# A change to a kernel

A Trainium2 kernel in raw Bass. Each change is traced through the code before it is run; then its result is given, and at the end why.

## The inputs

The reference program's inputs, by name, type and shape:

~~~text
x: float32 [8, 256, 128]
ctx_1024: float32 [8, 512, 128]
mask_SxS2_bk1: bool [256, 512]
L0_attn_Wq: float32 [128, 128]
L0_attn_bq: float32 [128]
L0_attn_Wk: float32 [128, 128]
L0_attn_bk: float32 [128]
L0_attn_Wv: float32 [128, 128]
L0_attn_bv: float32 [128]
L0_attn_Wo: float32 [128, 128]
L0_attn_bo: float32 [128]
L0_xattn_q_w: float32 [128, 128]
L0_xattn_q_b: float32 [128]
L0_xattn_k_w: float32 [128, 128]
L0_xattn_k_b: float32 [128]
L0_xattn_v_w: float32 [128, 128]
L0_xattn_v_b: float32 [128]
L0_xattn_o_w: float32 [128, 128]
L0_xattn_o_b: float32 [128]
L0_ffn_Wg: float32 [128, 8]
L0_ffn_bg: float32 [8]
L0_ffn_We: float32 [8, 128, 128]
L0_ffn_be: float32 [8, 128]
L1_attn_w_in: float32 [384, 128]
L1_attn_b_in: float32 [384]
L1_attn_w_out: float32 [128, 128]
L1_attn_b_out: float32 [128]
L1_xattn_Wq: float32 [128, 128]
L1_xattn_Wk: float32 [128, 128]
L1_xattn_Wv: float32 [128, 128]
L1_xattn_Wo: float32 [128, 128]
L1_xattn_lambda_param: float32 []
L1_xattn_ln1_g: float32 [128]
L1_xattn_ln1_b: float32 [128]
L1_xattn_ln2_g: float32 [128]
L1_xattn_ln2_b: float32 [128]
L1_xattn_ffn_w1: float32 [128, 512]
L1_xattn_ffn_b1: float32 [512]
L1_xattn_ffn_w2: float32 [512, 128]
L1_xattn_ffn_b2: float32 [128]
L1_ffn_w_up: float32 [512, 128]
L1_ffn_w_down: float32 [128, 512]
~~~

## The kernel

This version passes the check below. Parts that the changes do not touch are left out, as marked.

~~~python
# ... lines 1 to 5 stand in the diff
F32 = mybir.dt.float32
BF16 = mybir.dt.bfloat16
U8 = mybir.dt.uint8
ALU = mybir.AluOpType
ACT = mybir.ActivationFunctionType
AX = mybir.AxisListType
P = 128
B, S, D, SK = 8, 256, 128, 512
TQ, TK = S // P, SK // P
NE, FF = 8, 512
FC = FF // P
PARTS = 3
Q_OF = (0, 0, 0, 1, 2, 1)
K_OF = (1, 2, 0, 0, 0, 1)
NPROD = len(Q_OF)
NEG_MAX = -1.0e30
NEG_EXP = -3.0e38
LN_EPS, DEN_EPS, RMS_EPS = 1e-5, 1e-6, 1e-8
VW = 32
# ... lines 25 to 27 left out
KEYS = (S, SK, S, SK)
GROUPS = tuple(h // 4 for h in HEADS)
# ... lines 30 to 32 left out
V_AT = ((8, 17), (8, 17), (8, 17), (0,))
PROBS, QUAD, AHEAD = 8, 4, 2
MAX_ROWS = 4 * PARTS
HALF_ROWS = NPROD * 8
WIDE_ROWS = 64 + HALF_ROWS
LANES, SLOTS, WIDES, OUTS, OB, QN, MROWS = 3, 3, 2, 3, 1, 3, 4
CHAIN_OF = ("to0", "to1", "to2", "to3", "end")
PHASE_OF = {"to0": 0, "to1": 1, "to2": 2, "to3": 3}
ENGINES = ("pe", "act", "dve", "pool", "sp")
SEEN = 0.15
MAX_PE, MAX_DVE = (0, 0.23, 0.22, 0.23), (0, 0.68, 0.72, 0.62)
# ... lines 44 to 50 stand in the diff
            ("pe", "projected", 0.5, ("scaled kept",)), ("dve", "updated", 0.45, ("projected", "biased"))]
def norm_steps(n, before):
    return [("dve", "stats" + n, 0.8, before), ("pool", "root" + n, 1.6, ("stats" + n,)), ("act", "rows" + n, 0.8, ("root" + n,)),
            ("pe", "turned" + n, 0.28, ("rows" + n,)), ("act", "turned kept" + n, 0.35, ("turned" + n,))]
def take_steps(p):
    norm = norm_steps("", () if p == 0 else ("updated",) if p != 2 else ("expert 3 kept",))
    early = p in (1, 3)
    steps = norm + [("pe", "q", 0.45 if early else 0.9, ("turned kept",)),
# ... lines 59 to 80 left out
END_STEPS = [("dve", "stats 1", 1.4, ("updated",)), ("pool", "root 1", 1.0, ("stats 1",)), ("dve", "rows 1", 0.6, ("root 1",)),
# ... lines 82 to 88 left out
             ("pe", "down", 1.9, ("gelu",)), ("pe", "squares", 1.8, ("square",)), ("dve", "square sums", 0.2, ("squares", "down")),
             ("pool", "root 4", 1.7, ("square sums",)), ("dve", "last", 0.6, ("root 4",)), ("sp", "out", 0.6, ("last",))]
STEPS = {"to0": take_steps(0), "to1": CTX_STEPS + finish_steps(0) + take_steps(1), "to2": finish_steps(1) + EXPERT_STEPS + take_steps(2),
# ... lines 92 to 98 stand in the diff
    b: int
    slot: int = -1
# ... lines 101 to 121 left out
class Event:
    kind: str
    core: object = None
    g: int = 0
    i: int = 0
    n: int = 0
    run: object = None
    made: float = 0.0
    turn: int = 0
    first: bool = False
# ... lines 132 to 138 stand in the diff
    todo = [("to0", b, 0.0, None) for b in range(B)]
    slot_free, wide_free, out_free, query_free = [0.0] * SLOTS, [0.0] * WIDES, [0.0] * OUTS, [0.0] * QN
    query_of, query_before = {}, {}
    query_run = [None] * QN
    stacked, max_cores, exp_cores = [], [], []
# ... lines 144 to 150 left out
    max_core = exp_core = None
    exp_next = 0
    done = 0
# ... lines 154 to 157 left out
    def chain_ready(run, step, t):
        _, name, _, needs = step
        last = run.last
        if any(run.at.get(n, never) > t for n in needs):
            return False
        if name in FIRST_OF_BUFFERS and last and last.spread > t:
# ... lines 164 to 179 stand in the diff
    at_step = {e: [0] * LANES for e in ENGINES}
    t = 0.0
    while done < B:
# ... lines 183 to 189 stand in the diff
                    name, b, _, old = c
                    run = Run(name, b, l, old=old, last=by_lane[l][-1] if by_lane[l] else None)
                    if name != "end":
# ... lines 193 to 207 stand in the diff
            if free[e] > t:
                continue
            found = []
            for l in range(LANES):
                while at_run[e][l] < len(by_lane[l]) and at_step[e][l] == len(of[by_lane[l][at_run[e][l]].name][e]):
                    at_run[e][l] += 1
                    at_step[e][l] = 0
                if at_run[e][l] < len(by_lane[l]):
# ... lines 216 to 222 stand in the diff
                if bank and turn_queue and turn_queue[0].core.nm[turn_queue[0].g] <= t:
                    found.append((RANK["turn"], 0, "turn", None, turn_queue[0]))
                elif bank and max_core and max_core.maxima < MAX_UNITS[max_core.p] * GROUPS[max_core.p]:
# ... lines 226 to 243 left out
            if e == "dve" and max_queue:
                x = max_queue[0]
                if x.made <= t and (x.kind == "max" or turn_of[x] < MROWS or row_landed[turn_of[x] - MROWS] <= t):
                    found.append((RANK["max"], 0, "max", None, x))
            if e == "pool" and nm_queue and nm_queue[0].core.last_max[nm_queue[0].g] <= t:
# ... lines 249 to 254 stand in the diff
            if kind == "chain":
                _, name, us, _ = what
                at_step[e][run.lane] += 1
                order[e].append((t, Event(name, run=run)))
                end = t + us
# ... lines 260 to 287 left out
            elif kind in ("max", "turn") and e == "pe":
                if kind == "turn":
                    ev = turn_queue.pop(0)
                    us = TURN_PE
                    turn_of[ev] = len(turn_of)
                else:
# ... lines 294 to 296 left out
                    us = MAX_PE[core.p]
# ... lines 298 to 306 left out
            elif kind == "max":
                ev = max_queue.pop(0)
                us = MAX_DVE[ev.core.p] if ev.kind == "max" else TURN_DVE
# ... lines 310 to 375 left out
    for lane in by_lane:
        seen = {n: 0 for n in CHAIN_OF}
        for run in lane:
# ... lines 379 to 381 left out
ORDER, RUNS, EXP_CORES, QUERY_OF, QUERY_BEFORE, SLOT_USERS, WIDE_USERS, OUT_USERS = plan()
MADE_BY, MADE = [], []
for _, _e in ORDER["pe"]:
# ... lines 385 to 408 left out
    run = run.last
    while run and run.name not in names:
        run = run.last
# ... lines 412 to 426 left out
W_COLS = {}
# ... lines 428 to 434 left out
W_TOTAL = _at
W_LOADS = (0, W_COLS["q1"][0], W_COLS["q2"][0], W_COLS["up"][0], W_TOTAL)
# ... lines 437 to 441 left out
for _n, _w in (("v0", D), ("o0", D), ("v1", D), ("o1", D), ("v2", D), ("o2", D), ("ln1_g", D),
               ("ln1_b", D), ("ln2_g", D), ("ln2_b", D), ("ffn2", D), ("gate", NE), ("lambda", 1)):
# ... lines 444 to 467 stand in the diff
            return ctx.enter_context(nc.sbuf_tensor(name, shape, dt))
        def psum(name, shape, dt=F32):
            return ctx.enter_context(nc.psum_tensor(name, shape, dt))
        def sem(name):
            return ctx.enter_context(nc.semaphore(name))
        def sems(n, *names):
            return [[sem(f"{name}_{i}") for i in range(n)] for name in names]
# ... lines 475 to 478 left out
        rows = sb("rows", [P, R_TOTAL])
        ebias = sb("ebias", [NE, D])
        ident = sb("ident", [P, P])
        identb = sb("identb", [P, P], BF16)
        tri = sb("tri", [P, P])
        own = sb("own", [P, 16])
        first = sb("first", [P, NE, NE])
        maskq_add = sb("maskq_add", [P, TQ, SK], BF16)
        maskk_add = sb("maskk_add", [P, TK, S], BF16)
        winq_add = sb("winq_add", [P, 3, P], BF16)
        wink_add = sb("wink_add", [P, 2, P], BF16)
        constant = sb("constant", [P, 4, TQ])
        keep = sb("keep", [P, 1])
        absum = sb("absum", [P, 2])
        alpha = sb("alpha", [P, 2])
        ones_col = sb("ones_col", [P, 1])
        own_max = sb("own_max", [P, 8])
        X = sbs(B, "X", [P, TQ, D])
        QP = sbs(SLOTS, "QP", [P, 16, S], BF16)
        QW = sbs(WIDES, "QW", [P, 8, S], BF16)
        KS = sbs(SLOTS, "KS", [P, 8, SK], BF16)
        V = sbs(SLOTS, "V", [P, TK, 16, VW])
# ... lines 501 to 504 left out
        nm = sbs(SLOTS, "nm", [P, TQ, 16, PARTS], BF16)
# ... lines 506 to 514 left out
        stats = sbs(LANES, "stats", [P, TQ, 6])
        mv = sbs(LANES, "mv", [P, TQ, 2])
        rstd = sbs(LANES, "rstd", [P, TQ])
        nshift = sbs(LANES, "nshift", [P, TQ])
        rms = sbs(LANES, "rms", [P, TQ])
        ssum = sbs(LANES, "ssum", [P, TQ])
# ... lines 521 to 525 left out
        gp = sbs(LANES, "gp", [P, TQ, NE])
        rank = sbs(LANES, "rank", [P, TQ, NE])
# ... lines 528 to 533 stand in the diff
        AT = hT
        kTM = [t[:, 0:P] for t in hT]
        qn_of = {b: qn[q] for b, q in QUERY_OF.items()}
        maskq8 = probs[:, 0, :].bitcast(U8)[:, 0:TQ * SK].rearrange("p (t k) -> p t k", t=TQ)
# ... lines 538 to 544 stand in the diff
        ob = psum("ob", [P, OB, 512])
# ... lines 546 to 553 stand in the diff
        exp_scores, av_done, out_kept = sem("exp_scores"), sem("av_done"), sem("out_kept")
        probs_by = (sem("probs_by_dve"), sem("probs_by_act"))
        x_in, x_biased, x_updated = sems(B, "x_in", "x_biased", "x_updated")
        ctx_in, = sems(LANES, "ctx_in")
        stack_in, = sems(SLOTS, "stack_in")
        mrow_in, = sems(MROWS, "mrow_in")
        lane_free, bounce_in = sems(LANES, "lane_free", "bounce_in")
# ... lines 561 to 567 left out
        def w(name, lo=0, n=None):
            a, b = W_COLS[name]
            return W[:, a + lo:(a + lo + n) if n else b]
        def row(name):
            return rows[:, R_COLS[name][0]:R_COLS[name][1]]
        def c(name, i=0):
            return col[:, C_COLS[name] + i:C_COLS[name] + i + 1]
        def q_of(core, h, n=1):
# ... lines 576 to 586 left out
        class Chain:
            def __init__(self, eng, sem_):
                self.eng, self.sem, self.n = eng, sem_, 0
            def done(self, ins):
                self.n += 1
                ins.then_inc(self.sem, 1)
            def wait(self):
                self.eng.wait_ge(self.sem, self.n)
            def link(self, ins, plain=False):
                self.done(ins)
# ... lines 597 to 604 stand in the diff
            def load_x(b):
                sp.dma_start(X[b][:], x[b:b + 1].rearrange("o (t p) d -> p (o t) d", p=P)).then_inc(x_in[b], 16)
            def load_w(i):
                sp.dma_start(W[:, W_LOADS[i]:W_LOADS[i + 1]], weights[:, W_LOADS[i]:W_LOADS[i + 1]]).then_inc(w_in[i], 16)
# ... lines 609 to 627 stand in the diff
                every = at[1] - at[0] if len(at) > 1 else 1
                dst = bounce[l][at[0]:at[-1] + 1:every].rearrange("c p t -> p c t")[:, :, lo:lo + n]
                sp.dma_start(dst, parts[l][:, part, lo:lo + n].unsqueeze(1).to_broadcast([P, len(at), n])).then_inc(bounce_in[l], 16)
            def queries(run, parts_):
# ... lines 632 to 634 left out
            def keys(run, parts_):
# ... lines 636 to 638 left out
            def chain_steps(run):
                l = run.lane
                if run.name == "end":
                    yield "out"
                    sp.wait_ge(lane_free[l], N_RUNS(run) + 1)
                    sp.dma_start(out[run.b:run.b + 1].rearrange("o (t p) d -> p (o t) d", p=P), X[run.b][:]).then_inc(x_out, 16)
                    return
                core, p = run.new, run.new.p
                n, slot = KEYS[p], core.slot
# ... lines 648 to 681 left out
                for r in range(2):
                    if p == 3:
                        sp.dma_start(QW[core.wide][64 * r:64 * r + HALF_ROWS], back[HALF_ROWS * r:HALF_ROWS * (r + 1), :, 0:S]).then_inc(stack_in[slot], 16)
                        sp.dma_start(KS[slot][64 * r:64 * r + HALF_ROWS, :, 0:SK], back[HALF_ROWS * r:HALF_ROWS * (r + 1), :, S:S + n]).then_inc(stack_in[slot], 16)
                    else:
                        sp.dma_start(QP[slot][64 * r:64 * r + 64, r::2, :], back[0:64, r::2, 0:S]).then_inc(stack_in[slot], 16)
                        sp.dma_start(KS[slot][64 * r:64 * r + HALF_ROWS, :, 0:n], back[0:HALF_ROWS, r::2, S:S + n]).then_inc(stack_in[slot], 16)
                if p == 3:
                    sp.dma_start(QW[core.wide][HALF_ROWS:64], back[NPROD * 16:NPROD * 16 + 16, :, 0:S]).then_inc(stack_in[slot], 16)
            def row_of_maxima(e):
# ... lines 692 to 695 left out
                sp.wait_ge(stack_in[core.slot], STACK_TO[core])
                if core.p == 3:
                    for j in range(4):
                        at = HALF_ROWS + 2 * PARTS * (j % 2)
                        sp.dma_start(QW[core.wide][at:at + PARTS, 4 * g + j, :], row_[PARTS * j:PARTS * (j + 1), :]).then_inc(mrow_in[ring], 16)
                else:
                    for r in range(2):
# ... lines 703 to 709 stand in the diff
            chain = Chain(pool, pool_step)
            link, done = chain.link, chain.done
            G = nc.gpsimd
            def select(out_, op, fill, pattern, mult):
                link(G.affine_select(out=out_, in_=out_, compare_op=op, fill=fill, base=0, pattern=pattern, channel_multiplier=mult))
            def select_box(out_, pattern, base):
# ... lines 716 to 740 stand in the diff
                l = run.lane
                pool.wait_ge(ln_stats[l], N_STATS(run) + k)
                link(G.tensor_scalar(rstd[l][:], mv[l][:, :, 1], LN_EPS, None, ALU.add))
                return power(rstd[l][:], rstd[l][:], 0)
            def shift(run):
                l = run.lane
                link(G.tensor_scalar(nshift[l][:], mv[l][:, :, 0], -1.0, None, ALU.mult))
                G.tensor_tensor(nshift[l][:], nshift[l][:], rstd[l][:], ALU.mult).then_inc(ln_shift[l], 1)
            def split_keys(run, n):
# ... lines 750 to 752 left out
                G.tensor_copy(parts[l][:, 1, S:S + n], xs[l][:, S:S + n]).then_inc(k_part[l], 1)
                pool.wait_ge(k_part[l], parts_before + 2)
                G.tensor_tensor(parts[l][:, 2, S:S + n], xs[l][:, S:S + n], parts[l][:, 1, S:S + n], ALU.subtract).then_inc(k_part[l], 1)
            def take(run, p, k):
# ... lines 757 to 760 left out
                if p == 0:
                    yield "qf"
                    pool.wait_ge(xs_ready[l], N_TO0(run) + 1)
                    G.tensor_copy(qf[run.new.slot][:], xs[l][:, P:2 * P]).then_inc(qf_ready[l], 1)
                    yield "k parts"
                    pool.wait_ge(filled[l], fill(run, "keys"))
# ... lines 767 to 769 left out
                    split_keys(run, S)
            def bias(run, p):
# ... lines 772 to 777 stand in the diff
            def chain_steps(run):
                l, b, name = run.lane, run.b, run.name
                if name == "to0":
# ... lines 781 to 794 left out
                else:
                    yield "biased"
                    pool.wait_ge(x_updated[b], 4)
                    G.tensor_tensor(X[b][:], X[b][:], row("ln2_b").unsqueeze(1).to_broadcast([P, TQ, D]), ALU.add).then_inc(x_biased[b], 1)
# ... lines 799 to 802 left out
                    G.tensor_tensor(An[l][:], qn_of[b][:], row("ffn2").unsqueeze(1).to_broadcast([P, TQ, D]), ALU.add).then_inc(acc_biased[l], 1)
# ... lines 804 to 818 left out
            def minus_maxima(e):
                slot, g = e.core.slot, e.g
# ... lines 821 to 823 left out
                n = [nm[slot][:, :, 4 * g:4 * g + 4, a] for a in range(PARTS)]
                done(G.tensor_scalar(n[0], m, -1.0, None, ALU.mult))
                link(G.tensor_scalar(r, m, -1.0, None, ALU.mult))
# ... lines 827 to 843 stand in the diff
                for t in range(TQ):
                    ins = nc.tensor.transpose(side[:, l, t * P:(t + 1) * P], src[:, t, :], ident[:])
# ... lines 846 to 1031 left out
            def values(core, g, i, u):
                p = core.p
                turn_ = PHASES_TO[core] - 1
                bank = ob[:, turn_ % OB, (g % 2) * S:(g % 2 + 1) * S]
                first_, end = g == 0, g >= GROUPS[p] - 2
                pr = probs[:, u % PROBS, :]
                kt = i // 2
                heads = (2 * (i % 2), 2 * (i % 2) + 1)
                if g == 0 and i == 0:
                    pe.wait_ge(out_kept, turn_ + 1)
                if p == 0:
                    for t in range(TQ):
                        for j in heads:
                            at = ((j % 2) * TQ + t) * P
                            nc.tensor.matmul(bank[32 * j:32 * j + 32, t * P:(t + 1) * P], v_of(core, t, 4 * g + j), pr[:, at:at + P],
                                             start=(first_ and t == 0), stop=(end and t == 0), skip_group_check=True)
                    for j in heads:
                        ins = nc.tensor.matmul(bank[32 * j:32 * j + 32, P:2 * P], KV[core.slot][:, 4 * g + j, :], qf[core.slot][:],
                                               start=False, stop=end, skip_group_check=True)
                else:
                    n = (S, P)[kt] if p == 2 else S
                    last = 1 if p == 2 else TK - 1
                    for j in heads:
                        ins = nc.tensor.matmul(bank[32 * j:32 * j + 32, S - n:S], v_of(core, kt, 4 * g + j), pr[:, (j % 2) * n:(j % 2 + 1) * n],
                                               start=(first_ and kt == 0), stop=(end and kt == last), skip_group_check=True)
                ins.then_inc(av_done, 1)
            def value_sums(e):
                core, u = e.core, QUAD * e.n
                if e.g == 0:
                    pe.wait_ge(lane_free[core.run.lane], N_RUNS(core.run) + 1)
                pe.wait_ge(probs_by[MADE_BY[u + QUAD - 1]], MADE[u + QUAD - 1])
# ... lines 1063 to 1080 stand in the diff
                nc.scalar.copy(hT[l][:], side[:, l, 0:S]).then_inc(hT_ready[l], 1)
            def norm(run, k, src, dst):
# ... lines 1083 to 1090 left out
            def take(run, p, k):
# ... lines 1092 to 1094 left out
                if p == 3:
                    last = QUERY_BEFORE[run.b]
                    if last:
                        act.wait_ge(lane_free[last.lane], N_RUNS(last) + 1)
                norm(run, k, X[run.b], qn_of[run.b] if p == 3 else hn[l])
                yield "turned kept"
                turned(run, "turned")
                yield "q kept"
# ... lines 1103 to 1108 stand in the diff
                    ins = nc.scalar.activation(xs[l][:, S:2 * S], bank[:, S:2 * S], ACT.Identity, bias=c(f"k{p}"))
                ins.then_inc(q_kept[l], 1)
                act.wait_ge(q_kept[l], n + 1)
                if p == 0:
                    nc.scalar.activation(f32_scratch[l][:, 0:2 * S], xs[l][:, 0:2 * S], ACT.Exp).then_inc(xs_act[l], 1)
# ... lines 1114 to 1118 left out
                if p == 0:
                    yield "keys kept"
                    act.wait_ge(filled[l], fill(run, "keys"))
                    nc.scalar.copy(kTM[l], bank[:, 0:P]).then_inc(kTM_ready[l], 1)
            def ctx_keys(run, p):
                l = run.lane
                spread_kept(run)
                act.wait_ge(filled[l], fill(run, "ctx"))
                nc.scalar.activation(xs[l][:, S:S + SK], side[:, l, :], ACT.Identity, bias=c("zero") if p == 3 else c(f"k{p}")).then_inc(ctx_kept[l], 1)
                act.wait_ge(ctx_kept[l], N_CTX(run) + 1)
                nc.scalar.copy(parts[l][:, 0, S:S + SK], xs[l][:, S:S + SK]).then_inc(k_part[l], 1)
# ... lines 1130 to 1134 left out
            def chain_steps(run):
# ... lines 1136 to 1160 left out
                else:
# ... lines 1162 to 1177 left out
                    act.wait_ge(filled[l], fill(run, "up 0"))
                    nc.scalar.copy(xs[l][:, 0:2 * S], bank).then_inc(ffn_kept[l], 1)
                    yield "gelu"
                    act.wait_ge(filled[l], fill(run, "up 1"))
# ... lines 1182 to 1185 left out
                    act.wait_ge(ffn_kept[l], n * 4 + 4)
                    nc.scalar.activation(f32_scratch[l][:, 0:FC * S], xs[l][:], ACT.Square).then_inc(sq_ready[l], 1)
# ... lines 1188 to 1194 stand in the diff
            def keep_outputs(e):
                core = e.core
                act.wait_ge(av_done, UNITS_TO[core])
                last = OLD_RUN[OUT_BEFORE[core]] if OUT_BEFORE[core] else None
# ... lines 1199 to 1247 stand in the diff
                l = run.lane
                for t in range(TQ):
# ... lines 1250 to 1254 left out
            def split_queries(run):
# ... lines 1256 to 1259 left out
                dve.wait_ge(q_part[l], before + 2)
                V_.tensor_tensor(parts[l][:, 2, 0:S], xs[l][:, 0:S], parts[l][:, 1, 0:S], ALU.subtract).then_inc(q_part[l], 1)
# ... lines 1262 to 1267 stand in the diff
                for j, at in enumerate(V_AT[p]):
                    h = slice(8 * j, 8 * j + 8)
                    dst = V[slot][:, 0:tk, h, at:at + hd]
                    if p == 3:
                        ins = V_.tensor_copy(dst, vb)
                    else:
                        bias = row(f"v{p}").rearrange("p (h d) -> p h d", d=hd)[:, h, :]
                        ins = V_.tensor_tensor(dst, vb[:, :, h, :], bias.unsqueeze(1).to_broadcast([P, tk, 8, hd]), ALU.add)
                if p:
                    ins.then_inc(lane_free[l], 1)
            def take(run, p, k):
                l, b, slot = run.lane, run.b, run.new.slot
# ... lines 1280 to 1405 left out
            def chain_steps(run):
                l, b, name = run.lane, run.b, run.name
                bank = side[:, l, :]
                if name == "to0":
                    yield from take(run, 0, 1)
                elif name in ("to1", "to3"):
                    p = PHASE_OF[name]
                    yield from finish(run, p - 1)
                    yield from take(run, p, 1)
                elif name == "to2":
                    yield from finish(run, 1)
                    yield from experts(run)
                    yield from take(run, 2, 2)
                else:
                    n = N_END(run)
                    q, acc = qn_of[b], An[l]
                    yield from finish(run, 3)
                    yield from norm_affine(run, 1, acc, hn[l], "ln1_g", q, lambda t: row("ln1_b"))
                    normed.pop().then_inc(ln_rows[l], 1)
                    yield "sum"
                    dve.wait_ge(filled[l], fill(run, "ffn out"))
                    dve.wait_ge(acc_biased[l], n + 1)
                    link(V_.tensor_tensor(acc[:], acc[:], bank[:, 0:S].rearrange("p (t d) -> p t d", t=TQ), ALU.add))
                    dve.wait_ge(x_biased[b], 4)
                    yield from norm_affine(run, 2, acc, hn[l], "ln2_g", X[b], lambda t: X[b][:, t, :])
                    link(normed.pop())
                    stats_of(run, X[b])
                    yield "square sums"
                    dve.wait_ge(filled[l], fill(run, "squares"))
                    V_.tensor_scalar(ssum[l][:], bank[:, S:S + TQ], 1.0 / FF, None, ALU.mult).then_inc(rms_sum[l], 1)
                    yield "last"
                    dve.wait_ge(rms_root[l], n + 1)
                    for t in range(TQ):
                        ins = V_.scalar_tensor_tensor(X[b][:, t, :], bank[:, t * D:(t + 1) * D], rms[l][:, t:t + 1], X[b][:, t, :], ALU.mult, ALU.add)
                    ins.then_inc(lane_free[l], 1)
            def maxima(e):
                core, g, i = e.core, e.g, e.i
                slot = core.slot
# ... lines 1444 to 1460 left out
                else:
                    h, t = 4 * g + i // 2, i % 2
                    ins = V_.tensor_reduce(mx[slot][:, t, h:h + 1], bank, AX.X, ALU.max)
                ins.then_inc(max_used, 1)
# ... lines 1465 to 1475 stand in the diff
def kernel(**a):
    import concourse.bacc as bacc
    from concourse.bass_utils import run_bass_kernel_spmd
    a = {k: np.asarray(v) for k, v in a.items()}
    def turned(w, heads):
# ... lines 1481 to 1499 left out
    rows = {
# ... lines 1501 to 1517 left out
    def program():
        nc = bacc.Bacc("TRN2", target_bir_lowering=False, num_devices=1)
        args = [nc.dram_tensor(f"{k}_dram", v.shape, mybir.dt.from_np(v.dtype), kind="ExternalInput").ap() for k, v in arrays.items()]
        args.append(nc.dram_tensor("out_dram", (B, S, D), F32, kind="ExternalOutput").ap())
        decoder(nc, *args)
        return nc
# ... lines 1524 to 1527 left out
~~~

## The check

Each version is built for the chip and then run in the instruction-level simulator with its race detector on. The run must end, and the outputs must be finite and agree with the reference within bounds. A version can fail by a data race, a semaphore race, a deadlock, NaN or inf, wrong values, a read of memory that it has not written, or a refusal by the build. The simulator fills memory that was never written with NaN and refuses most reads of bytes that still belong to an earlier tile.

## Change 1, to the kernel above

~~~diff
--- before.py
+++ after.py
@@ -1,5 +1,6 @@
 from contextlib import ExitStack
 from dataclasses import dataclass, field
+from functools import partial
 import numpy as np
 import concourse.bass as bass
 from concourse import mybir
@@ -44,7 +45,17 @@
 EXP_PE, EXP_BY, AV_PE = (0.3, 0.46, 0.36, 0.3), (0.62, 0.6, 0.5, 0.6), (1.2, 1.0, 0.8, 1.0)
 NM_POOL, TURN_PE, TURN_DVE, KEEP_ACT = 1.2, 0.22, 0.28, 0.58
 ROW_SP, ROW_LANDS, STACK_LANDS, SPREAD_LANDS, CTX_LANDS = 0.6, 2.2, 7.0, 3.0, 3.5
-EARLY, X_LANDS = 8, 9.0
+ACTIVE, EARLY = 4, 12
+X_LANDS, W_LANDS, ROWS_LAND = (3.6, 5.6, 6.2), 6.6, 11.0
+TERNARY = 10
+PRELUDE = {
+    "pool": [("values 0", 3.0, (), 0.0), ("forms", 2.6, (), 0.0), ("values 1", 3.0, (), 0.0), ("window", 2.4, (), 0.0), ("values 2", 3.0, (), 0.0)]
+            + [(f"ternary {i}", 1.3, ("alpha",), 0.0) for i in range(TERNARY)],
+    "act": [("masks", 2.4, (), 13.0), ("lambda", 0.3, (), ROWS_LAND), ("magnitudes", 1.4, (), 16.0)],
+    "dve": [("keys 0", 2.4, (), 3.0), ("queries 0", 1.8, (), 0.0), ("own", 0.5, ("forms",), 0.0), ("keys 1", 2.4, (), 0.0), ("queries 1", 1.8, (), 0.0),
+            ("keys 2", 2.4, (), 0.0), ("queries 2", 1.8, (), 0.0), ("alpha", 0.5, ("magnitude sums", "lambda"), 0.0)],
+    "pe": [("magnitude sums", 0.4, ("magnitudes", "forms"), 0.0), ("ready", 0.0, ("masks", "window", "alpha", "own"), 0.0)],
+}
 def finish_steps(p):
     return [("pe", "outputs", 0.65, ()), ("pool", "biased", 0.75, ()),
             ("dve", "scaled", 0.95, ("outputs",)), ("pe", "scaled turned", 0.28, ("scaled",)), ("act", "scaled kept", 0.3, ("scaled turned",)),
@@ -92,7 +103,7 @@
          "to3": CTX_STEPS + finish_steps(2) + take_steps(3), "end": finish_steps(3) + END_STEPS}
 FREES_LANE = {"to0": "kv kept", "to1": "values", "to2": "values", "to3": "values", "end": "last"}
 FIRST_OF_BUFFERS = ("ctx kept", "q kept", "gating", "gates kept", "ffn 0 kept")
-RANK = {"turn": 1, "nm": 0, "row": 0, "max": 2, "exp": 3, "av": 4, "keep": 0.5}
+RANK = {"turn": -1, "nm": 0, "row": -1, "chain": 0, "keep": 0.5, "chain on TensorE": 1.5, "max": 2, "exp": 3, "av": 4}
 @dataclass(eq=False)
 class Core:
     p: int
@@ -132,7 +143,8 @@
     last: bool = False
 def plan():
     never = 1e9
-    free = {e: 0.0 for e in ENGINES}
+    free = dict(pe=2.0, act=3.5, dve=2.0, pool=2.4, sp=6.5)
+    made, to_make = {}, {e: list(PRELUDE.get(e, ())) for e in ENGINES}
     order = {e: [] for e in ENGINES}
     runs = []
     lane_free = [0.0] * LANES
@@ -164,16 +176,21 @@
             return False
         if name == "ctx load":
             return True
-        if name in ("ctx", "outputs", "stats") and lane_free[run.lane] > t or name == "stats" and t < X_LANDS:
+        if run.name == "end" and name == "turned 1" and made.get(f"ternary {TERNARY - 1}", never) > t:
+            return False
+        if name in ("ctx", "outputs", "stats") and lane_free[run.lane] > t or name == "stats" and run.name == "to0" and t < X_LANDS[min(run.b, 2)]:
+            return False
+        if run.name == "to0" and (name in ("q", "q kept") and t < W_LANDS or name == "values" and t < ROWS_LAND):
             return False
         if name == "outputs":
             return run.old.kept <= t and (run.name not in ("to1", "to3") or run.at.get("ctx kept", never) <= t)
         if name == "values":
-            return run.new.slot >= 0 or min(slot_free) <= t
+            slot = run.new.slot if run.new.slot >= 0 else slot_free.index(min(slot_free))
+            return slot_free[slot] <= t and made.get(f"values {slot}", never) <= t
         if name == "rows" and run.name == "to3":
             return min(query_free) <= t
         if name == "stack":
-            return run.new.slot >= 0 and run.spread <= t and (run.name != "to3" or min(wide_free) <= t)
+            return run.new.slot >= 0 and made.get(f"queries {run.new.slot}", never) <= t and run.spread <= t and (run.name != "to3" or min(wide_free) <= t)
         return True
     by_lane = [[] for _ in range(LANES)]
     at_run = {e: [0] * LANES for e in ENGINES}
@@ -183,7 +200,8 @@
         assert t < 3000, "the plan does not end"
         for l in range(LANES):
             if lane_free[l] <= t and (not by_lane[l] or FREES_LANE[by_lane[l][-1].name] in by_lane[l][-1].at):
-                found = [c for c in todo if c[2] <= t]
+                begun = len({r.b for r in runs}) - sum(r.name == "end" for r in runs)
+                found = [c for c in todo if c[2] <= t and (c[0] != "to0" or begun < ACTIVE)]
                 if found:
                     c = min(found, key=lambda c: c[1])
                     todo.remove(c)
@@ -193,15 +211,16 @@
                         run.new = Core(PHASE_OF[name], b, run=run)
                     runs.append(run)
                     by_lane[l].append(run)
+        ready = made.get("ready", never) <= t
         if max_core is None or max_core.maxima == MAX_UNITS[max_core.p] * GROUPS[max_core.p]:
             found = [c for c in stacked if c.p and c.stacked <= t and c not in max_cores]
-            if found:
-                max_core = min(found, key=lambda c: (c.p, c.b))
+            if found and ready:
+                max_core = min(found, key=lambda c: c.b - c.p)
                 max_cores.append(max_core)
         if exp_core is None or exp_next == EXP_UNITS[exp_core.p] * GROUPS[exp_core.p]:
             found = [c for c in stacked if c not in exp_cores and (c.stacked if c.p == 0 else c.rows[0]) <= t]
-            if found:
-                exp_core = min(found, key=lambda c: (c.p > 0, max_cores.index(c) if c.p else c.b))
+            if found and ready:
+                exp_core = min(found, key=lambda c: max_cores.index(c) if c.p else c.b)
                 exp_cores.append(exp_core)
                 exp_next = 0
         for e in ENGINES:
@@ -216,7 +235,7 @@
                     run = by_lane[l][at_run[e][l]]
                     step = of[run.name][e][at_step[e][l]]
                     if chain_ready(run, step, t):
-                        found.append((0, run.b, "chain", run, step))
+                        found.append((RANK["chain on TensorE" if e == "pe" else "chain"], run.b + CHAIN_OF.index(run.name), "chain", run, step))
             if e == "pe":
                 n = len(bank_used)
                 bank = n < 2 or bank_used[n - 2] <= t
@@ -249,6 +268,12 @@
                 found.append((RANK["nm"], 0, "nm", None, nm_queue[0]))
             if e == "sp" and row_queue and row_queue[0].made <= t:
                 found.append((RANK["row"], 0, "row", None, row_queue[0]))
+            if not found and to_make[e] and to_make[e][0][3] <= t and all(made.get(n, never) <= t for n in to_make[e][0][2]):
+                name, us, _, _ = to_make[e].pop(0)
+                order[e].append((t, Event(name)))
+                free[e] = t + us
+                made[name] = free[e] + SEEN
+                continue
             if not found:
                 continue
             _, _, kind, run, what = min(found, key=lambda f: f[:2])
@@ -444,24 +469,20 @@
     R_COLS[_n] = (_at, _at + _w)
     _at += _w
 R_TOTAL = _at
-def weave(lanes):
-    at = [next(lane, None) for lane in lanes]
-    while any(t is not None for t in at):
-        i = min((t, i) for i, t in enumerate(at) if t is not None)[1]
-        at[i] = next(lanes[i], None)
-def in_plan(engine, unit, chain_steps):
+def in_plan(engine, prelude, unit, chain_steps):
     begun = {}
-    for t, e in ORDER[engine]:
-        yield t
-        if e.run is None:
+    for _, e in ORDER[engine]:
+        if e.run is None and e.core is None:
+            prelude[e.kind]()
+        elif e.run is None:
             unit[e.kind](e)
-            continue
-        if e.run not in begun:
-            steps = chain_steps(e.run)
-            begun[e.run] = steps, next(steps)
-        steps, name = begun[e.run]
-        assert name == e.kind, (engine, name, e.kind)
-        begun[e.run] = steps, next(steps, None)
+        else:
+            if e.run not in begun:
+                steps = chain_steps(e.run)
+                begun[e.run] = steps, next(steps)
+            steps, name = begun[e.run]
+            assert name == e.kind, (engine, name, e.kind)
+            begun[e.run] = steps, next(steps, None)
 def decoder(nc, x, ctxT, maskq, maskk, weights, columns, rows_in, experts_bias, out):
     with ExitStack() as ctx:
         def sb(name, shape, dt=F32):
@@ -528,6 +549,7 @@
         gate = sbs(LANES, "gate", [P, TQ, NE])
         junk = sb("junk", [P, 2, SK], BF16)
         probs = sb("probs", [P, PROBS, FF])
+        tern = sb("tern", [P, 2, FF])
         parts = [t[:].rearrange("p (a t) -> p a t", a=PARTS) for t in scratch]
         f32_scratch = [t[:].bitcast(F32) for t in scratch]
         f1 = [t[:].rearrange("p (n t) -> p n t", n=FC) for t in xs]
@@ -538,7 +560,7 @@
         maskk8 = probs[:, 1, :].bitcast(U8)[:, 0:TK * S].rearrange("p (t q) -> p t q", t=TK)
         head_of = probs[:, 2, 0:P].rearrange("p (a h) -> p a h", a=8)
         zeros = probs[:, 3, :].bitcast(BF16)[:, 0:ZROWS * S].rearrange("p (c t) -> p c t", c=ZROWS)
-        wtmp, wneg, ones = probs[:, 4:6, :], probs[:, 6, :], probs[:, 2, P:2 * P]
+        ones = probs[:, 2, P:2 * P]
         bounce = [nc.dram_tensor(f"bounce{l}", (NPROD + ZROWS, P, S + SK), BF16, kind="Internal").ap() for l in range(LANES)]
         mb = psum("mb", [P, 2, 512])
         eb = psum("eb", [P, 2, 512])
@@ -546,8 +568,10 @@
         side = psum("side", [P, LANES, 512])
         w_in = [sem(f"w_in{i}") for i in range(len(W_LOADS) - 1)]
         const_in, ebias_in, masks_in, zero_rows, x_out = sem("const_in"), sem("ebias_in"), sem("masks_in"), sem("zero_rows"), sem("x_out")
-        pool_const, act_const, pe_const, masks_ready, ternary_ready = (
-            sem("pool_const"), sem("act_const"), sem("pe_const"), sem("masks_ready"), sem("ternary_ready"))
+        pool_const, forms_ready, window_ready, masks_ready, own_ready = (
+            sem("pool_const"), sem("forms_ready"), sem("window_ready"), sem("masks_ready"), sem("own_ready"))
+        rows_landed, lambda_exp, magnitudes, magnitude_sums, alpha_ready, ternary_ready = (
+            sem("rows_landed"), sem("lambda_exp"), sem("magnitudes"), sem("magnitude_sums"), sem("alpha_ready"), sem("ternary_ready"))
         slot_init, values_init = sem("slot_init"), sem("values_init")
         dve_step, pool_step = sem("dve_step"), sem("pool_step")
         max_scores, max_used, nm_ready = sem("max_scores"), sem("max_used"), sem("nm_ready")
@@ -597,8 +621,6 @@
                 self.wait()
                 if plain:
                     wait_alone(self.eng)
-        def program(engine, unit, chain_steps, *more):
-            weave([in_plan(engine, unit, chain_steps), *more])
         block = ctx.enter_context(nc.Block())
         @block.sync
         def _(sp):
@@ -609,19 +631,20 @@
             load_x(0)
             load_w(0)
             sp.dma_start(col[:], columns).then_inc(const_in, 16)
-            sp.dma_start(rows[:], rows_in.to_broadcast([P, R_TOTAL])).then_inc(const_in, 16)
-            for b in range(1, LANES):
-                load_x(b)
-            load_w(1)
+            load_x(1)
+            load_x(2)
+            sp.dma_start(rows[:], rows_in.to_broadcast([P, R_TOTAL])).then_inc(rows_landed, 16)
+            sp.wait_ge(pool_const, 1)
+            for l in range(LANES):
+                sp.dma_start(bounce[l][NPROD:].rearrange("c p t -> p c t")[:, :, 0:S], zeros).then_inc(zero_rows, 16)
             sp.dma_start(maskq8, maskq.rearrange("(t p) k -> p t k", p=P)).then_inc(masks_in, 16)
             sp.dma_start(maskk8, maskk.rearrange("(t p) q -> p t q", p=P)).then_inc(masks_in, 16)
-            sp.wait_ge(pool_const, 2)
-            for l in range(LANES):
-                sp.dma_start(bounce[l][NPROD:].rearrange("c p t -> p c t")[:, :, 0:S], zeros).then_inc(zero_rows, 16)
-            for i in range(2, len(W_LOADS) - 1):
-                load_w(i)
+            load_w(3)
+            load_w(1)
+            load_x(3)
+            load_w(2)
             sp.dma_start(ebias[:], experts_bias).then_inc(ebias_in, 16)
-            for b in range(LANES, B):
+            for b in range(4, B):
                 load_x(b)
             def spread(l, part, of, lo, n):
                 at = [i for i in range(NPROD) if of[i] == part]
@@ -703,7 +726,7 @@
                         at = 64 * r + HALF_ROWS
                         sp.dma_start(QP[core.slot][at:at + MAX_ROWS, 4 * g + r:4 * g + 4:2, :],
                                      row_[:].unsqueeze(1).to_broadcast([MAX_ROWS, 2, S])).then_inc(mrow_in[ring], 16)
-            program("sp", {"row": row_of_maxima}, chain_steps)
+            in_plan("sp", {}, {"row": row_of_maxima}, chain_steps)
             sp.wait_ge(x_out, B * 16)
         @block.gpsimd
         def _(pool):
@@ -716,25 +739,57 @@
                 link(G.affine_select(out=out_, in_=out_, compare_op=ALU.is_ge, fill=0.0, base=base, pattern=pattern, channel_multiplier=1))
                 link(G.affine_select(out=out_, in_=out_, compare_op=ALU.is_gt, fill=0.0, base=PARTS - base,
                                      pattern=[[-a_, n_] for a_, n_ in pattern], channel_multiplier=-1))
-            for t_, v_ in ((ident[:], 0.0), (identb[:], 0.0), (tri[:], 1.0), (head_of, 0.0), (first[:], 1.0),
-                           (winq_add[:], 0.0), (wink_add[:], 0.0), (ones_col[:], 1.0), (ones, 1.0), (own_max[:], 1.0), (zeros, 0.0)):
-                done(G.memset(t_, v_))
             for i, v_ in enumerate((-0.5, 0.5, -1.0, RMS_EPS)):
-                link(G.memset(constant[:, i, :], v_))
+                done(G.memset(constant[:, i, :], v_))
+            done(G.memset(zeros, 0.0))
+            done(G.memset(own_max[:], 1.0))
+            link(G.memset(ident[:], 0.0))
             select(ident[:], ALU.not_equal, 1.0, [[-1, P]], 1)
+            G.memset(ssum[0][:], 0.0).then_inc(pool_const, 1)
             for r in range(2):
                 select_box(own_max[64 * r:64 * r + 64].rearrange("p (g j) -> p g j", j=2), [[0, 4], [-2 * PARTS, 2]],
                            -(HALF_ROWS + PARTS * r))
-            select(tri[:], ALU.is_ge, 0.0, [[1, P]], -1)
-            select(head_of, ALU.not_equal, 1.0, [[-16, 8], [-1, 16]], 1)
-            select(identb[:], ALU.not_equal, 1.0, [[-1, P]], 1)
-            select(first[:], ALU.is_gt, 0.0, [[1, NE], [-1, NE]], 0)
-            for i, sign in ((0, -1), (1, 1), (2, -1)):
-                select(winq_add[:, i, :], ALU.is_ge, NEG_MAX, [[sign, P]], -sign)
-            for i, sign in ((0, 1), (1, -1)):
-                select(wink_add[:, i, :], ALU.is_ge, NEG_MAX, [[sign, P]], -sign)
-            G.memset(ssum[0][:], 0.0).then_inc(pool_const, 2)
-            pool.wait_ge(const_in, 2 * 16)
+            G.memset(ssum[1][:], 0.0).then_inc(pool_const, 1)
+            def forms():
+                for t_, v_ in ((identb[:], 0.0), (tri[:], 1.0), (head_of, 0.0), (first[:], 1.0), (ones_col[:], 1.0)):
+                    done(G.memset(t_, v_))
+                link(G.memset(ones, 1.0))
+                select(tri[:], ALU.is_ge, 0.0, [[1, P]], -1)
+                select(head_of, ALU.not_equal, 1.0, [[-16, 8], [-1, 16]], 1)
+                select(identb[:], ALU.not_equal, 1.0, [[-1, P]], 1)
+                select(first[:], ALU.is_gt, 0.0, [[1, NE], [-1, NE]], 0)
+                G.memset(ssum[0][:], 0.0).then_inc(forms_ready, 1)
+            def window():
+                done(G.memset(winq_add[:], 0.0))
+                link(G.memset(wink_add[:], 0.0))
+                for i, sign in ((0, -1), (1, 1), (2, -1)):
+                    select(winq_add[:, i, :], ALU.is_ge, NEG_MAX, [[sign, P]], -sign)
+                for i, sign in ((0, 1), (1, -1)):
+                    select(wink_add[:, i, :], ALU.is_ge, NEG_MAX, [[sign, P]], -sign)
+                G.memset(ssum[1][:], 0.0).then_inc(window_ready, 1)
+            def clear_values(i):
+                link(G.memset(V[i][:], 0.0))
+                for j, at in enumerate(V_AT[0]):
+                    ins = G.memset(V[i][:, :, 8 * j:8 * j + 8, at + 8:at + 9], 1.0)
+                ins.then_inc(values_init, 1)
+            def ternary(i):
+                n, step = divmod(i, TERNARY // 2)
+                weight, over, under = w(("up", "down")[n]), tern[:, 0, :], tern[:, 1, :]
+                if step == 0:
+                    pool.wait_ge(alpha_ready, 1)
+                    link(G.tensor_scalar(over, weight, alpha[:, n:n + 1], None, ALU.is_gt))
+                elif step == 1:
+                    link(G.tensor_scalar(under, weight, -1.0, alpha[:, n:n + 1], ALU.mult, ALU.is_gt))
+                elif step == 2:
+                    link(G.tensor_tensor(over, over, under, ALU.subtract))
+                elif step == 3:
+                    link(G.tensor_tensor(over, over, weight, ALU.subtract))
+                else:
+                    ins = G.tensor_tensor(weight, weight, over, ALU.add)
+                    if n == 0:
+                        link(ins)
+                    else:
+                        ins.then_inc(ternary_ready, 1)
             def power(out_, in_, i):
                 return G.tensor_tensor(out_, in_, constant[:, i, :], ALU.pow)
             def root(run, k):
@@ -772,6 +827,7 @@
                 b = run.b
                 if p == 0:
                     pool.wait_ge(x_in[b], 16)
+                    pool.wait_ge(rows_landed, 16)
                 else:
                     pool.wait_ge(x_updated[b], p if p == 1 else 3)
                 G.tensor_tensor(X[b][:], X[b][:], row(f"o{p}").unsqueeze(1).to_broadcast([P, TQ, D]), ALU.add).then_inc(x_biased[b], 1)
@@ -827,17 +883,13 @@
                 link(G.tensor_tensor(r, r, n[0], ALU.subtract))
                 link(G.tensor_copy(n[1], r))
                 G.tensor_tensor(n[2], r, n[1], ALU.subtract).then_inc(nm_ready, 1)
-            def values():
-                for i in range(SLOTS):
-                    yield 0.5 + 5 * i
-                    link(G.memset(V[i][:], 0.0))
-                    for j, at in enumerate(V_AT[0]):
-                        ins = G.memset(V[i][:, :, 8 * j:8 * j + 8, at + 8:at + 9], 1.0)
-                    ins.then_inc(values_init, 1)
-            program("pool", {"nm": minus_maxima}, chain_steps, values())
+            prelude = {"forms": forms, "window": window}
+            prelude.update({f"values {i}": partial(clear_values, i) for i in range(SLOTS)})
+            prelude.update({f"ternary {i}": partial(ternary, i) for i in range(TERNARY)})
+            in_plan("pool", prelude, {"nm": minus_maxima}, chain_steps)
         @block.tensor
         def _(pe):
-            pe.wait_ge(pool_const, 2)
+            pe.wait_ge(pool_const, 1)
             def turn(run, k, src):
                 l = run.lane
                 pe.wait_ge(ln_rows[l], N_TURNS(run) + k)
@@ -1063,18 +1115,19 @@
                 for j in range(QUAD):
                     g, i = divmod(QUAD * e.g + j, EXP_UNITS[core.p])
                     values(core, g, i, u + j)
-            def prelude():
-                yield 19.0
-                pe.wait_ge(act_const, 2)
-                nc.tensor.matmul(mb[:, 0, 0:2], ones, absum[:], start=True, stop=True).then_inc(pe_const, 1)
-                yield 24.0
+            def sum_magnitudes():
+                pe.wait_ge(magnitudes, 1)
+                pe.wait_ge(forms_ready, 1)
+                nc.tensor.matmul(mb[:, 0, 0:2], ones, absum[:], start=True, stop=True).then_inc(magnitude_sums, 1)
+            def ready():
                 pe.wait_ge(masks_ready, 1)
-            program("pe", {"max": scores_for_maxima, "turn": turn_maxima, "exp": scores, "av": value_sums}, chain_steps, prelude())
+                pe.wait_ge(window_ready, 1)
+            in_plan("pe", {"magnitude sums": sum_magnitudes, "ready": ready},
+                    {"max": scores_for_maxima, "turn": turn_maxima, "exp": scores, "av": value_sums}, chain_steps)
         @block.scalar
         def _(act):
-            act.wait_ge(const_in, 2 * 16)
-            act.wait_ge(pool_const, 2)
-            nc.scalar.activation(keep[:], row("lambda"), ACT.Exp, scale=1.0).then_inc(act_const, 1)
+            act.wait_ge(pool_const, 1)
+            nc.scalar.activation(nshift[LANES - 1][:], constant[:, 0, :], ACT.Exp)
             def turned(run, what):
                 l = run.lane
                 act.wait_ge(filled[l], fill(run, what))
@@ -1103,6 +1156,8 @@
                 act.wait_ge(filled[l], fill(run, "q"))
                 if KEYS[p] == S:
                     spread_kept(run)
+                if p == 0:
+                    act.wait_ge(const_in, 16)
                 cq = c("zero") if p == 3 else c(f"q{p}")
                 ins = nc.scalar.activation(xs[l][:, 0:S], bank[:, 0:S], ACT.Identity, bias=cq)
                 if KEYS[p] == S:
@@ -1188,7 +1243,11 @@
             def exponentials(e):
                 core, u = e.core, e.n
                 act.wait_ge(exp_scores, u + 1)
-                if u >= PROBS:
+                if u < PROBS:
+                    act.wait_ge(zero_rows, 16 * LANES)
+                    act.wait_ge(own_ready, 1)
+                    act.wait_ge(magnitude_sums, 1)
+                else:
                     act.wait_ge(av_done, u - PROBS + 1)
                 n = 2 * P if core.p == 2 and e.i >= 2 else FF
                 nc.scalar.activation(probs[:, u % PROBS, 0:n], eb[:, u % 2, 0:n], ACT.Exp, scale=SCALE[core.p]).then_inc(probs_by[1], 1)
@@ -1199,49 +1258,41 @@
                 if last:
                     act.wait_ge(filled[last.lane], fill(last, "outputs"))
                 nc.scalar.copy(OT[core.out][:].rearrange("p g q -> p (g q)"), ob[:, e.n % OB, :]).then_inc(out_kept, 1)
-            def prelude():
-                yield 18.0
+            def masks():
+                act.wait_ge(masks_in, 2 * 16)
+                nc.scalar.activation(maskq_add[:], maskq8, ACT.Copy, scale=NEG_MAX)
+                nc.scalar.activation(maskk_add[:], maskk8, ACT.Copy, scale=NEG_EXP).then_inc(masks_ready, 1)
+            def lambda_():
+                act.wait_ge(rows_landed, 16)
+                nc.scalar.activation(keep[:], row("lambda"), ACT.Exp).then_inc(lambda_exp, 1)
+            def magnitudes_():
                 act.wait_ge(w_in[3], 16)
                 for i in range(2):
-                    ins = nc.scalar.activation(wtmp[:, i, :], w(("up", "down")[i]), ACT.Abs, accum_out=absum[:, i:i + 1])
-                ins.then_inc(act_const, 1)
-                yield 24
-                act.wait_ge(ternary_ready, 1)
-            program("act", {"exp": exponentials, "keep": keep_outputs}, chain_steps, prelude())
+                    ins = nc.scalar.activation(tern[:, i, :], w(("up", "down")[i]), ACT.Abs, accum_out=absum[:, i:i + 1])
+                ins.then_inc(magnitudes, 1)
+            in_plan("act", {"masks": masks, "lambda": lambda_, "magnitudes": magnitudes_}, {"exp": exponentials, "keep": keep_outputs}, chain_steps)
         @block.vector
         def _(dve):
             chain = Chain(dve, dve_step)
             link, done = chain.link, chain.done
             V_ = nc.vector
-            def prelude():
-                yield 0
-                dve.wait_ge(pool_const, 2)
-                for i in range(SLOTS):
-                    V_.tensor_copy(KS[i][:], own_max[:].unsqueeze(2).to_broadcast([P, 8, SK]))
-                    V_.memset(QP[i][:], 0.0).then_inc(slot_init, 1)
-                    yield 4.0 * (i + 1)
-                dve.wait_ge(masks_in, 2 * 16)
-                link(V_.tensor_scalar(maskq_add[:], maskq8, NEG_MAX, None, ALU.mult))
-                link(V_.tensor_scalar(maskk_add[:], maskk8, NEG_EXP, None, ALU.mult))
-                V_.tensor_reduce(own[:], head_of.rearrange("p a h -> p h a"), AX.X, ALU.add).then_inc(masks_ready, 1)
-                dve.wait_ge(masks_ready, 1)
-                dve.wait_ge(act_const, 1)
+            dve.wait_ge(pool_const, 2)
+            def clear_keys(i):
+                V_.tensor_copy(KS[i][:], own_max[:].unsqueeze(2).to_broadcast([P, 8, SK]))
+            def clear_queries(i):
+                V_.memset(QP[i][:], 0.0).then_inc(slot_init, 1)
+            def own_heads():
+                dve.wait_ge(forms_ready, 1)
+                V_.tensor_reduce(own[:], head_of.rearrange("p a h -> p h a"), AX.X, ALU.add).then_inc(own_ready, 1)
+                dve.wait_ge(own_ready, 1)
+            def alpha_():
+                dve.wait_ge(lambda_exp, 1)
                 link(V_.tensor_scalar(keep[:], keep[:], 1.0, None, ALU.add))
                 link(V_.reciprocal(keep[:], keep[:]))
-                dve.wait_ge(zero_rows, 16 * LANES)
-                yield 20.0
-                dve.wait_ge(act_const, 2)
-                dve.wait_ge(pe_const, 1)
-                link(V_.tensor_scalar(alpha[:], mb[:, 0, 0:2], 0.5 / (D * FF), None, ALU.mult))
+                dve.wait_ge(magnitude_sums, 1)
+                V_.tensor_scalar(alpha[:], mb[:, 0, 0:2], 0.5 / (D * FF), None, ALU.mult).then_inc(alpha_ready, 1)
                 for i in range(2):
                     V_.memset(junk[:, 0, i:i + 1], 0.0).then_inc(max_used, 1)
-                for i, n in enumerate(("up", "down")):
-                    link(V_.tensor_scalar(wtmp[:, i, :], w(n), alpha[:, i:i + 1], None, ALU.is_gt))
-                    link(V_.tensor_scalar(wneg, w(n), -1.0, alpha[:, i:i + 1], ALU.mult, ALU.is_gt))
-                    link(V_.tensor_tensor(wtmp[:, i, :], wtmp[:, i, :], wneg, ALU.subtract))
-                    link(V_.tensor_tensor(wtmp[:, i, :], wtmp[:, i, :], w(n), ALU.subtract))
-                    link(V_.tensor_tensor(w(n), w(n), wtmp[:, i, :], ALU.add))
-                V_.memset(junk[:, 0, 2:3], 0.0).then_inc(ternary_ready, 1)
                 for i in range(OB):
                     V_.memset(junk[:, 0, 3 + i:4 + i], 0.0).then_inc(out_kept, 1)
             def stats_of(run, src):
@@ -1262,6 +1313,8 @@
             def values(run, p):
                 l, slot, heads, hd, tk = run.lane, run.new.slot, HEADS[p], HD[p], KEYS[p] // P
                 dve.wait_ge(filled[l], fill(run, "v"))
+                if p == 0:
+                    dve.wait_ge(rows_landed, 16)
                 dve.wait_ge(values_init, slot + 1)
                 slot_emptied(dve, run)
                 vb = side[:, l, 0:tk * D].rearrange("p (t h d) -> p t h d", t=tk, d=hd)
@@ -1465,11 +1518,17 @@
             def masked_products(e):
                 u = e.n
                 dve.wait_ge(exp_scores, u + 1)
+                if u == 0:
+                    dve.wait_ge(zero_rows, 16 * LANES)
+                    dve.wait_ge(masks_ready, 1)
                 if u >= PROBS:
                     dve.wait_ge(av_done, u - PROBS + 1)
                 V_.tensor_tensor(probs[:, u % PROBS, :].rearrange("p (j q) -> p j q", j=4), eb[:, u % 2, :].rearrange("p (j q) -> p j q", j=4),
                                  tri[:].unsqueeze(1).to_broadcast([P, 4, P]), ALU.mult).then_inc(probs_by[0], 1)
-            program("dve", {"max": maxima, "turn": maxima, "exp": masked_products}, chain_steps, prelude())
+            prelude = {"own": own_heads, "alpha": alpha_}
+            prelude.update({f"keys {i}": partial(clear_keys, i) for i in range(SLOTS)})
+            prelude.update({f"queries {i}": partial(clear_queries, i) for i in range(SLOTS)})
+            in_plan("dve", prelude, {"max": maxima, "turn": maxima, "exp": masked_products}, chain_steps)
 def in_order(w, heads):
     w = w.reshape(heads, D // heads, -1)
     return w.transpose(1, 0, 2).reshape(D, -1)
~~~

### Trace

1. Hunks in order.
- Imports: `partial`.
- Constants: `ACTIVE`, the landing times and `PRELUDE`; new `RANK`.
- `plan`: new free times, `made`, `ready`, and prelude events placed among the others.
- `in_plan`: dispatches events that have neither run nor core; `weave` goes.
- SBUF: `tern` [P,2,512] F32 replaces `wtmp` and `wneg` in `probs[4:7]`.
- Semaphores: `act_const` and `pe_const` go; `forms_ready`, `window_ready`, `own_ready`, `rows_landed`, `lambda_exp`, `magnitudes`, `magnitude_sums` and `alpha_ready` come.
- SP: `const_in` now counts `col` only; rows use `rows_landed`; loads are reordered.
- Pool: constants are split into `forms` and `window`, and values and ternary become prelude steps.
- PE: waits `pool_const` 1 and gains two prelude steps.
- ACT: an early Exp into `nshift[LANES - 1]`; masks, lambda and magnitudes become prelude steps.
- DVE: keys, queries, own and alpha; new waits in `values` and at `u == 0`.

2. `pool_const`. The memsets of `constant`, `zeros` and `own_max` are `done`, and the memset of `ident` is `link`ed. `link` waits the full chain count. `select(ident)` links again, then `ssum[0]` raises `pool_const` to 1. SP reads `zeros`, PE `ident` and ACT `constant[:, 0, :]`, all at count 1. `own_max` boxes are linked before the second increment, and DVE waits 2. Each reader is covered.

3. Do the aliases in `probs` survive until the first product? Slots 0 and 1 hold masks read by ACT; DVE at `u == 0` waits `masks_ready`. Slot 2 holds `head_of`, read by DVE itself with `dve.wait_ge(own_ready, 1)`, and `ones`, read by PE. DVE `alpha_` waits `magnitude_sums`, and the plan's `ready` needs `alpha`, so that wait precedes any unit. Slot 3 is `zeros`: `dve.wait_ge(zero_rows, 16 * LANES)`. For `u < PROBS`, ACT waits `zero_rows`, `own_ready` and `magnitude_sums`. Slots 4 to 6 no longer hold weights. `tri` is covered by the `forms_ready` wait in `own_heads`.

4. `tern`. ACT writes rows 0 and 1 with Abs and raises `magnitudes`; PE waits it and raises `magnitude_sums`; DVE waits that and raises `alpha_ready`; Pool waits that before its first write of `over`. Each Pool step links before the next, and the second weight starts after the first is linked. All operands are SBUF on Pool, so no PSUM rule is met. `absum` is written before PE reads it by the same chain. `w("up")` and `w("down")` lie in load 3, waited by ACT through `w_in[3]`.

5. `ternary_ready`: the ACT wait on it is removed and none is printed in its place. The PE steps `up` and `down` are left out. In `plan`, `turned 1` of an end run stays back until `ternary 9` is made. Pool chain work of end runs issued after ternary 9 would also carry the order onward, so nothing printed fails here.

6. `mb[:, 0, 0:2]`: PE writes it after `magnitudes` and `forms_ready`. DVE reads it into `alpha`, then two memsets raise `max_used` to 2. VectorE is strict FIFO, so the later memset's increment follows the read. `out_kept` gets its one count after that.

7. `rows` and `col`. DVE `values` for p 0 waits `rows_landed` 16; Pool `bias` for p 0 does too; ACT lambda does. ACT waits `const_in` 16 before `c("q0")`. A leftover hidden wait for 32 on `const_in` cannot be seen; the two printed ones are both removed.

8. Mask forms by ACT: `ACT.Copy` with scale -1e30 and -3e38 gives bf16 values inside range; u8 input 0 gives zero. PE waits `masks_ready` in `ready`, before any score.

9. Space: `tern` adds 4096 bytes per partition; the total cannot be formed from the printed lines.

10. The new ACT instruction `nc.scalar.activation(nshift[LANES - 1][:], constant[:, 0, :], ACT.Exp)` writes `nshift[2]`, [P,2], and increments nothing. Who writes `nshift[2]` next? Pool, in `shift`: `link(G.tensor_scalar(nshift[l][:], mv[l][:, :, 0], -1.0, None, ALU.mult))` with l = 2. Is the ACT write ordered before it?

11. The plan by hand. At t = 0 lanes 0, 1, 2 take to0 of b = 0, 1, 2 (`ACTIVE` is 4). DVE: keys 0 from 3.0 to 5.4, stats of b 0 to 6.2, of b 1 to 7.0, of b 2 to 7.8. Pool: values 0 from 2.4 to 5.4, forms to 8.0, root of b 0 to 9.6, root of b 1 to 11.2. ACT rows of b 0 run about 9.75 to 10.55, PE turned to 10.98, ACT turned kept to about 11.5; q comes later. So at 11.2 Pool's `qf` and `k parts` of b 0 are not ready, and root of b 2 is placed next.

12. Waits Pool has made by then: its own chain, and `ln_stats` from DVE for lanes 0, 1, 2. What has DVE waited on when it does the stats of b 2? `pool_const` 2 and, by its role, `x_in`. X loads 0 to 2 are issued by SP before its first printed wait. None of these derives from ACT. ACT itself waits only `pool_const` 1 before the write. Nothing printed joins the ACT write to Pool's later write of the same bytes. The middle case, lane 0 or 1, has no such ACT write. Later lane 2 runs are ordered, since ACT rows then lie between.

13. Is there a hidden closer? The head of Pool's `take` is left out; `root`, which is printed, waits `ln_stats` only, besides its own chain. In the before version ACT wrote `keep` there, and DVE waited `act_const`. The new write has no such signal. In time the ACT write comes several microseconds earlier, so values are right; only the ordering is absent.

14. The sibling scratch writes: `ssum[0]` and `ssum[1]` are Pool memsets raising `forms_ready` and `window_ready`, which DVE and PE wait on long before `square sums`. They are ordered.

15. Deadlock: each prelude wait names a producer that `PRELUDE` or the landing times place earlier, and SP waits only `pool_const` 1 among its loads. No cycle shows.

16. Weighing: the one fault found is a write after write on `nshift[2]`, ACT against Pool, which no semaphore orders. A detector that goes by semaphores would be expected to report it at the first lane 2 `shift`. Doubt stays over the left-out head of `take` and over how the detector treats accesses far apart in time. Space and the ternary hand-over are lesser risks. The forecast is a data race.

Verdict before the run: it fails with a data race (chance of passing: 45 in 100).

### Result

The version failed with a data race.

~~~text
RaceCondition: Single-core race (core 0)
WRITE(nshift2) without proper synchronization with prior op WRITE(nshift2) which is Activation instruction #1, but this WRITE is only synchronized with Activation instructions through #0.
Prior Instruction I-9186 : ACT Activation wait:S[pool_const]>=1 out=[dt.float32@nshift2_set:[[2, 128], [1, 2]]] in=[dt.float32@constant_set:[[8, 128], [1, 2]], 0, 1, 0] func=ActivationFunctionType.Exp 
Current Instruction I-1220 :  PL TensorScalarPtr wait:S[pool_step]>=31 out=[dt.float32@nshift2_set:[[2, 128], [1, 2]]] in=[dt.float32@mv2_set:[[4, 128], [2, 2]], -1] op0=AluOpType.mult reverse0=False op1=AluOpType.bypass reverse1=False apply_transpose=False is_tensor_scalar_addr=False is_scalar_tensor_tensor=False is_tensor_tensor_scan=False negate_second_output=False  update:S[pool_step]++1
~~~

## Trying a fix

Steps 10 to 12 found this fault. In the message, Activation #1 is ACT's early Exp into `nshift[2]`, and I-1220 is Pool's `shift` for lane 2, which waits `pool_step` 31 and is synchronized with ACT only through #0. The scratch output needs an ordered next writer.

~~~diff
--- before.py
+++ after.py
@@ -1128,5 +1128,5 @@
         def _(act):
             act.wait_ge(pool_const, 1)
-            nc.scalar.activation(nshift[LANES - 1][:], constant[:, 0, :], ACT.Exp)
+            nc.scalar.activation(ssum[LANES - 1][:], constant[:, 0, :], ACT.Exp)
             def turned(run, what):
                 l = run.lane
~~~

The Exp now writes `ssum[2]`, which has the same shape. Its one printed writer in a chain is DVE at `square sums` of an end run, after `filled` for the squares; PE likely reached those through later ACT results, so the early write is ordered. No space or count changes. A left-out early use of `ssum`, or a second race hidden by the stop, such as one at the ternary weights, is the remaining risk; a pass is more likely. Chance of passing: 77 in 100.

The patched version passed the check.

The run confirms that the race on `nshift2` is gone and that the check finds none in its place; the patched version was not run on a chip. The patch cures the fault: the early Exp stays, and no wait or space is added. That `ssum[2]` has no earlier user, and that DVE's later write is ordered through PE, was in part a guess at left-out lines; the run agrees with it.

## Why change 1 failed

The deciding rule is in the Trainium skill's architecture overview: engines run independently, and only semaphores order them. Being early in the plan is no order.

Before the change the first Exp wrote `keep` with `.then_inc(act_const, 1)`, and DVE waited `act_const` before it used that tile.

On a chip the order is equally missing. A late ACT write would replace Pool's shift, though the plan puts it microseconds earlier; actual harm was not run.

The trace in hindsight. Steps 10 to 13 decided the case and hold.

Step 13 rested on the left-out head of `take`; the message settles that it holds no closing wait. It also settles that the detector reports accesses far apart in time.

Steps 5 and 9 left the removed `ternary_ready` wait and the space total open. The patched version keeps both as they are, so the check accepts them.

To carry over. When an instruction is added only for its side effect, its output is still a write. Check that a chain of semaphores, direct or through other engines, orders it against every access that another engine makes to those bytes. The signal need not be its own: in the patched version the Exp still increments nothing.
